# A change to a kernel

A Trainium2 kernel in raw Bass. Each change is traced through the code before it is run; then its result is given, and at the end why.

## The kernel

This version passes the check below. Parts that the changes do not touch are left out, as marked.

~~~python
from contextlib import ExitStack
import concourse.bass as bass
from concourse import mybir
F32 = mybir.dt.float32
F32R = mybir.dt.float32r
ALU = mybir.AluOpType
ACT = mybir.ActivationFunctionType
P = 128
EPS = 1e-5
NOBODY = 1e9
SLOT_TILE = 256
def inside(s, n):
    return not isinstance(s, int) or 0 <= s < n
def wait(eng, sem, count):
    if not isinstance(count, int) or count > 0:
        eng.wait_ge(sem, count)
def hold(pool, scratch, held, step, *waits):
    for sem, count in waits:
        wait(pool, sem, count)
    wait(pool, held, step)
    pool.tensor_tensor(scratch[:, 0:1], scratch[:, 1:2], scratch[:, 1:2], ALU.add).then_inc(held, 1)
# ... lines 22 to 27 left out
def layernorm_scales(pool, consts, moments, var, minus_mean, rstd, offset, ordered, s, ready):
    pool.tensor_tensor(var[:, :], moments[:, :, 1], consts[:, EPSILON, :], ALU.add)
    pool.tensor_tensor(minus_mean[:, :], moments[:, :, 0], consts[:, MINUS_ONE, :], ALU.mult).then_inc(ordered, 1)
# ... lines 31 to 33 left out
    pool.tensor_tensor(offset[:, :], minus_mean[:, :], rstd[:, :], ALU.mult).then_inc(ready, 1)
# ... lines 35 to 44 left out
def landed_of_four(s, p, dmas=1):
    return (s - p + 4) * (4 * dmas)
# ... lines 47 to 54 left out
def first_pass(nc, x, attn_w, mix, decay, first, ident, tri, ones, ffn_w, shared_biases, gate_w, gate_b, experts,
               region_start, numbers, limits, tile_slots, land_base, expert_w, w_split, gates, count, tile_of, x1_dram,
               shared_y, slots_x, expert_biases, eye, own_rows, own_s):
    SEQS, T, C = x.shape
    SUBS = T // P
# ... lines 60 to 64 left out
    TILES = tile_slots.shape[1]
# ... lines 66 to 77 left out
    with ExitStack() as ctx:
# ... lines 79 to 82 left out
        def sem(name):
            return ctx.enter_context(nc.semaphore(f"f_{name}"))
# ... lines 85 to 96 left out
        on = sb("on", [P, SUBS, C])
# ... lines 98 to 103 left out
        tile_no = sb("tile_no", [P, TILES])
        land_s = sb("land_base", [1, TILES])
# ... lines 106 to 182 left out
        assert TILES * E + max(E * LIMITS, ROW) <= SUBS * C
# ... lines 184 to 186 left out
        began, ended, at_tile = (room[:, :, :].rearrange("p j c -> p (j c)")[:, 0:TILES * E]
                                 .rearrange("p (t e) -> p t e", e=E) for room in (xn, *x_in))
        expert_no = sb("expert_no", [1, TILES])
        same_as = sb("same_as", [1, TILES])
        w_raw = sb("w_raw", [P, HALF_W])
        w_high = sb("w_high", [P, HALF_W], F32R)
        number = sb("number", [P, TILES])
        unused = sb("unused", [P, TILES])
# ... lines 195 to 255 left out
        y_stored = [sem(f"y_stored{half}") for half in range(2)]
# ... lines 257 to 289 left out
        def _(sp):
# ... lines 291 to 308 left out
            sp.dma_start(tile_no[:, :], tile_slots.to_broadcast([P, TILES])).then_inc(consts_in, 16)
            sp.dma_start(land_s[:, :], land_base).then_inc(consts_in, 16)
# ... lines 311 to 313 left out
            def clear_tails():
# ... lines 315 to 317 left out
                for e in range(E):
                    clear(sp.value_load(free_slot[0:1, e:e + 1], min_val=e * REGION, max_val=(e + 1) * REGION - TILE))
            def store_y(s, half):
                sp.wait_ge(y_read, 2 * s + half + 1)
                at = (s * 2 + half) * (T // 2)
                sp.dma_start(by_tiles(shared_y[bass.ds(at, T // 2), :]), y[half][:, :, :]).then_inc(y_stored[half], 16)
            def body(i, par):
                if isinstance(i, int) and i == END - 1:
# ... lines 326 to 347 left out
                if inside(n, SEQS) and not (isinstance(n, int) and n < 2):
                    wait(sp, xn_ready, n - 1)
                    sp.dma_start(x_in[par][:, :, :], by_tiles(x[n, :, :])).then_inc(x_loaded[par], 16)
                if inside(i, SEQS):
                    half = i % 2 if isinstance(i, int) else par
# ... lines 353 to 373 left out
            for p in range(2):
                sp.wait_ge(x1_stored[p], 16 * (SEQS // 2))
                sp.wait_ge(y_stored[p], 16 * SEQS)
                sp.wait_ge(sent[p], 16 * 2 * SUBS * (SEQS // 2))
        @block.tensor
        def _(pe):
            pe.wait_ge(first_consts_in, 16 * 3)
            def turn(s):
# ... lines 382 to 384 left out
                wait(pe, on_ready, min(s - 1, SEQS) if isinstance(s, int) else s - 1)
# ... lines 386 to 389 left out
            def kvr(s, c, chunks):
# ... lines 391 to 398 left out
                for part, hi, lo in ((HERE, z_hi[:, 0, :], z_lo[:, 0, :]),
# ... lines 400 to 403 left out
                    if isinstance(s, int) and s == 0:
# ... lines 405 to 413 left out
            def project(s):
# ... lines 415 to 417 left out
                if isinstance(s, int) and s == 0:
                    pe.wait_ge(wo_lo_ready, 1)
                wait(pe, zlo_ready, min(s + 2, SEQS) if isinstance(s, int) else s + 2)
# ... lines 421 to 440 left out
            def route(s, p):
# ... lines 442 to 444 left out
                if isinstance(s, int) and s == 0:
# ... lines 446 to 459 left out
            def inner(s, p, q):
                if not inside(s, SEQS):
                    return
                if q == 0:
                    pe.wait_ge(flo_ready, 2 * s + 2)
                    if isinstance(s, int) and s == 0:
# ... lines 466 to 475 left out
            def outer(s, half):
                if not inside(s, SEQS):
                    return
                if half == 0:
                    pe.wait_ge(hlo_ready, (s + 1) * Q)
                    if isinstance(s, int) and s == 0:
                        pe.wait_ge(w2_lo_ready, 1)
                    pe.wait_ge(counts_read, min(s + 2, SEQS) if isinstance(s, int) else s + 2)
# ... lines 484 to 513 left out
        def _(act):
# ... lines 515 to 542 left out
            def high(s):
# ... lines 544 to 547 left out
                if not isinstance(s, int) or s > 0:
# ... lines 549 to 600 left out
            def read_y(s, half):
# ... lines 602 to 604 left out
                if not isinstance(s, int) or s > 0:
                    act.wait_ge(y_stored[half], 16 * s)
# ... lines 607 to 649 left out
        def _(dve):
# ... lines 651 to 681 left out
            def scans(s, c):
# ... lines 683 to 685 left out
                dve.tensor_tensor(ekv[c][:, :], ek[c][:, :], v_ps[:, :], ALU.mult).then_inc(ekv_ready, 1)
                dve.tensor_tensor(num[c][:, :], eku[c][:, :], v_ps[:, :], ALU.mult).then_inc(v_used, 1)
                wait(dve, bd_ready, 2 * s + c - 1)
                dve.tensor_tensor_scan(b_sum[c][:, 1:T + 1], ew[:, c:c + 1].to_broadcast([P, T]), ek[c][:, :],
                                       0.0, ALU.mult, ALU.add)
                dve.wait_ge(ekv_ready, 2 * s + c + 1)
                dve.tensor_tensor_scan(a_sum[c][:, 1:T + 1], ew[:, c:c + 1].to_broadcast([P, T]), ekv[c][:, :],
                                       0.0, ALU.mult, ALU.add).then_inc(scans_ready, 1)
            def denominator(s, c):
# ... lines 695 to 698 left out
                dve.scalar_tensor_tensor(out=den[c][:, :], in0=er[c][:, :], scalar=1.0, in1=den[c][:, :],
                                         op0=ALU.add, op1=ALU.mult).then_inc(den_ready, 1)
# ... lines 701 to 705 left out
            def gate(s, c, n):
# ... lines 707 to 710 left out
                dve.tensor_tensor(g[c][:, :], num[c][:, :], den[c][:, :], ALU.mult).then_inc(g_ready, 1)
# ... lines 712 to 724 left out
            def product(s, q):
# ... lines 726 to 729 left out
                dve.scalar_tensor_tensor(out=h[q][:, :], in0=h3_ps[:, :], scalar=bias[:, 1, q:q + 1],
                                         in1=act_h[q % 2][:, :], op0=ALU.add, op1=ALU.mult).then_inc(h_ready, 1)
            def by_rows(v, n):
                return v[:, None, :].to_broadcast([P, SUBS, n])
            def add_gate_bias(s):
# ... lines 735 to 737 left out
                dve.tensor_tensor(lg[:, :, :], logits_ps[:, :, 0:E], by_rows(gate_bias, E), ALU.add).then_inc(ranking, 1)
            def add_low_logits(s, p):
# ... lines 740 to 742 left out
                dve.tensor_tensor(lg[:, :, :], lg[:, :, :], logits_ps[:, :, E:2 * E], ALU.add).then_inc(ranking, 1)
                dve.wait_ge(ranking, s * RANK_STEPS + 2)
                dve.tensor_tensor(shift[:, 0:1], lg[:, 0, 0:1], logits_ps[:, 0, 0:1], ALU.add)
            def rank_experts(s):
# ... lines 747 to 765 left out
                dve.tensor_tensor(mask[:, SUBS:2 * SUBS, :], chosen[:, :, 0, :], chosen[:, :, 1, :], ALU.add)\
                    .then_inc(mask_ready, 1)
            def read_counts(s):
# ... lines 769 to 771 left out
                dve.tensor_tensor(pos[:, :, :], rank_ps, by_rows(count, E), ALU.add).then_inc(placing, 1)
                dve.wait_ge(prob_ready, s + 1)
                dve.tensor_reduce(prob_sum[:, :], prob[:, :, :], mybir.AxisListType.X, ALU.add).then_inc(placing, 1)
                dve.wait_ge(placing, s * PLACE_STEPS + 2)
                dve.tensor_tensor(count[:, :], count[:, :], total_ps, ALU.add).then_inc(counts_read, 1)
            def place(s, p):
# ... lines 778 to 783 left out
                dve.tensor_tensor(picked[:, :, :, :], chosen[:, :, :, :],
                                  pos[:, :, None, :].to_broadcast([P, SUBS, 2, E]), ALU.mult)
                then(dve.reciprocal(gate_of[:, :, 0], prob_sum[:, :]), 3)
                dve.tensor_reduce(slot[:, :, :], picked[:, :, :, :], mybir.AxisListType.X, ALU.add)
                then(dve.tensor_tensor(gate_of[:, :, 1], prob[:, :, 1], gate_of[:, :, 0], ALU.mult), 4)
                then(dve.tensor_tensor(weighed[:, :, :, :], chosen[:, :, :, :],
                                       gate_of[:, :, :, None].to_broadcast([P, SUBS, 2, E]), ALU.mult), 5)
                wait(dve, sent[p], landed(s - 2, p, 2 * SUBS))
                dve.tensor_copy(at[p][:, :, :], slot[:, :, :])
                dve.tensor_copy(xf[p][:, :, C + 2], gate_of[:, :, 1])
                dve.tensor_tensor(xf[p][:, :, C + 3], gate_of[:, :, 0], gate_of[:, :, 1], ALU.subtract)
                dve.tensor_tensor(gates[:, tiles, 0:E], weighed[:, :, 0, :], weighed[:, :, 1, :], ALU.add)\
                    .then_inc(placing, 1)
                dve.wait_ge(numbered, s + 1)
                dve.tensor_copy(xf[p][:, :, C + 1], slot[:, :, 0]).then_inc(at_ready, 1)
            def low_w(s):
                if not inside(s, SEQS):
                    return
                dve.wait_ge(w_hi_ready, s + 1)
                dve.tensor_tensor(w_raw[:, :].bitcast(F32R), w_raw[:, :], w_high[:, :].bitcast(F32), ALU.subtract)\
                    .then_inc(w_lo_ready, 1)
            def tile_slots_out():
                done = [0]
                def then(ins):
                    done[0] += 1
                    ins.then_inc(tiling, 1)
                    dve.wait_ge(tiling, done[0])
                dve.wait_ge(turned, SEQS)
                dve.memset(ends[:, 0:1], 0.0)
                dve.memset(one[:, :], 1.0)
                then(dve.tensor_tensor(tokens_of[:, :], count[:, :], region_s[:, :], ALU.subtract))
                then(dve.tensor_tensor(over[:, :, :], tokens_of[:, :, None].to_broadcast([P, E, LIMITS]),
                                       limits_s[:, None, :].to_broadcast([P, E, LIMITS]), ALU.is_gt))
                then(dve.tensor_reduce(used[:, :], over[:, :, :], mybir.AxisListType.X, ALU.add))
                then(dve.tensor_scalar(used[:, :], used[:, :], float(SLOT_TILE), None, ALU.mult))
                then(dve.tensor_tensor_scan(ends[:, 1:E + 1], one[:, :].to_broadcast([P, E]), used[:, :], 0.0, ALU.mult,
                                            ALU.add))
                slots_at = tile_no[:, :, None].to_broadcast([P, TILES, E])
                dve.tensor_tensor(began[:, :, :], slots_at, ends[:, None, 0:E].to_broadcast([P, TILES, E]), ALU.is_ge)
                then(dve.tensor_tensor(ended[:, :, :], slots_at, ends[:, None, 1:E + 1].to_broadcast([P, TILES, E]),
                                       ALU.is_ge))
                then(dve.tensor_tensor(at_tile[:, :, :], began[:, :, :], ended[:, :, :], ALU.subtract))
                then(dve.tensor_tensor(shift[:, :], region_s[:, :], ends[:, 0:E], ALU.subtract))
                then(dve.tensor_tensor(began[:, :, :], shift[:, None, :].to_broadcast([P, TILES, E]),
                                       tile_no[:, :, None].to_broadcast([P, TILES, E]), ALU.add))
                then(dve.tensor_tensor(at_tile[:, :, :], at_tile[:, :, :], began[:, :, :], ALU.mult))
                dve.tensor_reduce(number[:, :], at_tile[:, :, :], mybir.AxisListType.X, ALU.add)
                then(dve.tensor_scalar(unused[:, :], ended[:, :, E - 1], float(E * REGION), None, ALU.mult))
                then(dve.tensor_tensor(tile_of["start"][:, :], number[:, :], unused[:, :], ALU.add))
                then(dve.tensor_reduce(number[:, :], ended[:, :, :], mybir.AxisListType.X, ALU.add))
                then(dve.tensor_scalar(expert_no[:, :], number[0:1, :], float(E - 1), None, ALU.min))
                dve.tensor_copy(tile_of["slot"][:, :], tile_of["start"][0:1, :])
                dve.tensor_copy(tile_of["expert"][:, :], expert_no[:, :])
# ... lines 837 to 848 stand in the diff
                moments_x(i + 1, 1 - par)
                f_low(i - 2, par, 1)
                aggregate(LN_X, i + 1, 1 - par)
                scans(i, 0)
                add_gate_bias(i - 2)
                moments_o(i - 1, 1 - par)
                add_low_logits(i - 2, par)
                aggregate(LN_O, i - 1, 1 - par)
                rank_experts(i - 2)
                denominator(i, 0)
                invert(i, 0, slice(0, T // 2))
                read_counts(i - 2)
                invert(i, 0, slice(T // 2, T))
                gate(i, 0, 2)
                place(i - 2, par)
                product(i - 2, 0)
                scans(i, 1)
                moments_x1(i - 1, 1 - par)
                product(i - 2, 1)
                aggregate(LN_X1, i - 1, 1 - par)
                low_w(i)
                product(i - 2, 2)
                denominator(i, 1)
                low(i + 1)
                invert(i, 1, slice(0, T))
                gate(i, 1, 3)
                if isinstance(i, int) and i == SEQS + 1:
                    dve.wait_ge(counts_read, SEQS)
                    dve.tensor_copy(free_slot[:, :], count[0:1, :]).then_inc(free_ready, 1)
            def mix_part(part, c, by):
                for which in (K, V, R):
                    last = dve.tensor_scalar(w_mixed[:, which, part, :], w_all[:, which, c, :], by[:, which, c:c + 1], None,
                                             ALU.mult)
                last.then_inc(mixed_ready, 1)
            def low_part(part):
                dve.wait_ge(whi_ready, (HERE, REST, SHIFT).index(part) + 1)
                dve.tensor_tensor(w_lo[:, :, part, :], w_mixed[:, :, part, :], words(w_hi[:, :, part, :]), ALU.subtract)\
                    .then_inc(wlo_ready, 1)
            dve.wait_ge(mix_in, 16)
            dve.tensor_scalar(unmix, mix_c, -1.0, 1.0, ALU.mult, ALU.add).then_inc(mixes_ready, 1)
            dve.wait_ge(mixes_ready, 1)
            dve.tensor_tensor(both, mix_c, unmix, ALU.add).then_inc(mixes_ready, 1)
            moments_x(0, 0)
            aggregate(LN_X, 0, 0)
            dve.wait_ge(mixes_ready, 2)
# ... lines 894 to 902 left out
            dve.tensor_scalar(u[:, :], first_c[:, :], 1.0 / T, None, ALU.mult).then_inc(u_ready, 1)
# ... lines 904 to 915 left out
        def _(pool):
# ... lines 917 to 933 left out
            def running_sums(s, c):
# ... lines 935 to 937 left out
                pool.tensor_tensor(num[c][:, :], num[c][:, :], a_sum[c][:, 0:T], ALU.add)
                wait(pool, g_ready, 2 * s + c - 1)
                pool.tensor_tensor(den[c][:, :], b_sum[c][:, 0:T], eku[c][:, :], ALU.add).then_inc(bd_ready, 1)
# ... lines 941 to 946 left out
            def add_x(s, p):
# ... lines 948 to 953 left out
                pool.tensor_tensor(x1[p][:, :, :], on[:, :, :], x_res[p][:, :, :], ALU.add).then_inc(x1_ready, 1)
# ... lines 955 to 967 left out
            def body(i, par):
# ... lines 969 to 971 left out
                if isinstance(i, int) and i == SEQS:
# ... lines 973 to 994 left out
def expert_tiles(nc, tiles, parts, slots, dst, weights, own_s, out_biases, tile_of, gates, ahead):
    C = dst.shape[1]
    ROW = slots.shape[1]
    CC, SUBS = C // P, SLOT_TILE // P
# ... lines 999 to 1005 left out
    TOKENS = dst.shape[0] - 2 * T
    with ExitStack() as ctx:
        def sb(label, shape, dt=F32):
            return ctx.enter_context(nc.sbuf_tensor(f"e_{label}", shape, dt))
        def psum(label, shape):
            return ctx.enter_context(nc.psum_tensor(f"e_{label}", shape, F32))
        def sem(label):
            return ctx.enter_context(nc.semaphore(f"e_{label}"))
        eye = ahead["eye"]
        w13_all = [[sb(f"w13_{q}{p}", [P, 2 * PART + (2 * parts if q == parts - 1 else 0)], F32R) for q in range(parts)]
                   for p in range(2)]
        w2_all = [sb(f"w2_{p}", [P, 2 * W2], F32R) for p in range(2)]
        x_in = [sb(f"x_in{p}", [P, SUBS, ROW]) for p in range(4)]
        z_hi = [sb(f"z_hi{p}", [P, CC, T], F32R) for p in range(2)]
        z_lo = [sb(f"z_lo{p}", [P, CC, T], F32R) for p in range(2)]
        act_h = [sb(f"act_h{q}", [P, T]) for q in range(parts)]
        h = [sb(f"h{p}", [P, parts, T]) for p in range(2)]
        h_hi = [sb(f"h_hi{p}", [P, parts, T], F32R) for p in range(2)]
        h_lo = [sb(f"h_lo{p}", [P, parts, T], F32R) for p in range(2)]
        y = [sb(f"y{p}", [P, SUBS, C]) for p in range(4)]
        own = sb("own", [P, tiles, SUBS])
        spare_row = [sb(f"spare_row{p}", [P, SUBS]) for p in range(2)]
        first_too = sb("first_too", [P, SUBS])
        more = sb("more", [P, SUBS])
        gate = [sb(f"gate{p}", [P, SUBS]) for p in range(4)]
        row_at = [sb(f"row_at{p}", [P, SUBS], mybir.dt.uint32) for p in range(4)]
        scratch = sb("scratch", [P, 2])
        b_raw = sb("b_raw", [G, C])
        b_low = sb("b_low", [G, C], F32R)
        turn_ps = [psum(f"turn_ps{p}", [P, CC, T]) for p in range(2)]
        h_ps = [psum(f"h_ps{q}", [P, 2, T]) for q in range(parts)]
        y_ps = [psum(f"y_ps{p}", [P, SUBS, C]) for p in range(2)]
        b_in = sem("b_in")
        b_split = sem("b_split")
        gates_split = sem("gates_split")
        own_ready = sem("own_ready")
        w13_loaded = [[sem(f"w13_loaded{q}{p}") for q in range(parts)] for p in range(2)]
        w2_loaded = [sem(f"w2_loaded{p}") for p in range(2)]
        x_loaded = [sem(f"x_loaded{p}") for p in range(4)]
        turned = sem("turned")
        zhi_ready = sem("zhi_ready")
        zlo_ready = sem("zlo_ready")
        h13_done = sem("h13_done")
        silu_ready = sem("silu_ready")
        h_ready = sem("h_ready")
        hhi_ready = sem("hhi_ready")
        hlo_ready = sem("hlo_ready")
        y_done = sem("y_done")
        y_read = sem("y_read")
        y_stored = [sem(f"y_stored{p}") for p in range(4)]
        rows_ordered = sem("rows_ordered")
        rows_read = sem("rows_read")
        scratch_ready = sem("scratch_ready")
        held = sem("held")
        block = ctx.enter_context(nc.Block())
        LOOP = (4, 4 * ((tiles - 4) // 4))
        HI, LO = range(2)
        def words(ap):
            return ap.bitcast(F32)
        def w13(p, q, part):
            return w13_all[p % 2][q][:, part * PART:(part + 1) * PART].rearrange("p (a b n) -> p a b n", a=2, b=CC)
        def w2(p, part):
            return w2_all[p % 2][:, part * W2:(part + 1) * W2].rearrange("p (a n) -> p a n", a=parts)
        def bias(p, which, q):
            at = 2 * PART + which * parts + q
            return words(w13_all[p % 2][parts - 1][:, at:at + 1])
        def load_w(eng, n, *loads):
            e = eng.value_load(tile_of["expert"][0:1, bass.ds(n, 1)], min_val=0, max_val=E - 1)
            changed = eng.value_load(tile_of["new"][0:1, bass.ds(n, 1)], min_val=0, max_val=1)
            for to, at, done, waits in loads:
                for sem, count in waits:
                    wait(eng, sem, count)
                eng.dma_start(words(to[:, :]), weights[:, bass.ds(e * W_ALL + at, to.shape[1])], cond=changed)\
                    .then_inc(done, 16)
        @block.sync
        def _(sp):
            def load_x(n, p):
                if not inside(n, tiles):
                    return
                at = sp.value_load(tile_of["slot"][0:1, bass.ds(n, 1)], min_val=0, max_val=slots.shape[0] - T)
                wait(sp, turned, n - 3)
                wait(sp, rows_read, n - 3)
                sp.dma_start(x_in[p][:, :, :], slots[bass.ds(at, T), :].rearrange("(p j) c -> p j c", p=P))\
                    .then_inc(x_loaded[p], 16)
            def body(i, par):
                if isinstance(i, int) and i == 0:
                    sp.dma_start(b_raw[:, :], out_biases).then_inc(b_in, 16)
                if isinstance(i, int) and i == 3:
                    sp.wait_ge(b_split, 2)
                    for rows, low in ((slice(G, 2 * G), words(ahead["b_out"][0:G, :])), (slice(2 * G, 3 * G), words(b_low[:, :]))):
                        sp.dma_start(words(ahead["b_out"][rows, :]), low).then_inc(ahead["b_ready"], 16)
                load_x(i + 4, par)
                n = i + 4 if isinstance(i, int) and i < 0 else i + 2
                if inside(n, tiles) and not (isinstance(i, int) and i in (-2, -1)):
                    p = par % 2
                    load_w(sp, n, (w13_all[p][0], 0, w13_loaded[p][0], ((h13_done, (n - 2) * parts + 1),)),
                           (w13_all[p][1], 2 * PART, w13_loaded[p][1], ((h13_done, (n - 1) * parts), (h_ready, (n - 1) * parts))))
            steps_by_four(sp, body, -4, *LOOP, tiles)
            for p in range(4):
                sp.wait_ge(y_stored[p], 16 * SUBS * ((tiles + 3 - p) // 4))
        @block.tensor
        def _(pe):
            def turn(s, p):
                if not inside(s, tiles):
                    return
                pe.wait_ge(x_loaded[p], landed_of_four(s, p))
                wait(pe, zlo_ready, s - 1)
                for c in range(CC):
                    for j in range(SUBS):
                        last = pe.transpose(turn_ps[p % 2][:, c, j * P:(j + 1) * P],
                                            x_in[p][:, j, c * P:(c + 1) * P], eye[:, :])
                last.then_inc(turned, 1)
            def inner(s, p, q):
                if not inside(s, tiles):
                    return
                if q == 0:
                    pe.wait_ge(zlo_ready, s + 1)
                pe.wait_ge(w13_loaded[p % 2][q], landed(s, p % 2))
                wait(pe, h_ready, (s - 1) * parts + q + 1)
                for which in range(2):
                    n = 0
                    for c in range(CC):
                        for part, z in ((HI, z_hi), (HI, z_lo), (LO, z_hi)):
                            last = pe.matmul(h_ps[q][:, which, :], w13(p, q, part)[:, which, c, :],
                                             z[p % 2][:, c, :], start=(n == 0), stop=(n == 5))
                            n += 1
                last.then_inc(h13_done, 1)
            def outer(s, p):
                if not inside(s, tiles):
                    return
                pe.wait_ge(hlo_ready, s + 1)
                pe.wait_ge(w2_loaded[p % 2], landed(s, p % 2))
                wait(pe, y_read, s - 1)
                for j in range(SUBS):
                    n = 0
                    for q in range(parts):
                        for a, part in ((h_hi, HI), (h_lo, HI), (h_hi, LO)):
                            last = pe.matmul(y_ps[p % 2][:, j, :], a[p % 2][:, q, j * P:(j + 1) * P],
                                             w2(p, part)[:, q, :], start=(n == 0), stop=(n == 3 * parts - 1))
                            n += 1
                last.then_inc(y_done, 1)
            def body(i, par):
                for q in range(parts):
                    inner(i, par, q)
                turn(i + 2, (par + 2) % 4)
                outer(i - 1, (par + 3) % 4)
            steps_by_four(pe, body, -2, *LOOP, tiles + 1)
        @block.scalar
        def _(act):
            def high(s, p):
                if not inside(s, tiles):
                    return
                act.wait_ge(turned, s + 1)
                wait(act, h13_done, (s - 1) * parts)
                act.activation(z_hi[p % 2][:, :, :], turn_ps[p % 2][:, :, :], ACT.Copy).then_inc(zhi_ready, 1)
            def silu(s, p, q):
                if not inside(s, tiles):
                    return
                act.wait_ge(h13_done, s * parts + q + 1)
                if q == 0:
                    act.wait_ge(w13_loaded[p % 2][parts - 1], landed(s, p % 2))
                act.activation(act_h[q][:, :], h_ps[q][:, 0, :], ACT.Silu, bias=bias(p, 0, q)).then_inc(silu_ready, 1)
            def h_high(s, p):
                if not inside(s, tiles):
                    return
                act.wait_ge(h_ready, (s + 1) * parts)
                wait(act, y_done, s - 1)
                act.activation(h_hi[p % 2][:, :, :], h[p % 2][:, :, :], ACT.Copy).then_inc(hhi_ready, 1)
            def body(i, par):
                if inside(i, tiles):
                    load_w(act, i, (w2_all[par % 2], 2 * W13 + 2 * parts, w2_loaded[par % 2], ((y_done, i - 1),)))
                for q in range(parts):
                    silu(i, par, q)
                high(i + 2, (par + 2) % 4)
                h_high(i, par)
            steps_by_four(act, body, -2, *LOOP, tiles)
        @block.vector
        def _(dve):
            dve.tensor_tensor(own[:, :, :], tile_of["start"][:, :, None].to_broadcast([P, tiles, SUBS]),
                              own_s[:, None, :].to_broadcast([P, tiles, SUBS]), ALU.add).then_inc(own_ready, 1)
            for p in range(2):
                dve.tensor_scalar(spare_row[p][:, :], own_s[:, :], float(TOKENS + p * T), None, ALU.add)\
                    .then_inc(own_ready, 1)
            dve.wait_ge(own_ready, 3)
            def low(s, p):
                if inside(s, tiles):
                    dve.wait_ge(zhi_ready, s + 1)
                    dve.tensor_tensor(z_lo[p % 2][:, :, :], turn_ps[p % 2][:, :, :], words(z_hi[p % 2][:, :, :]),
                                      ALU.subtract).then_inc(zlo_ready, 1)
            def product(s, p, q):
                if not inside(s, tiles):
                    return
                dve.wait_ge(silu_ready, s * parts + q + 1)
                dve.scalar_tensor_tensor(out=h[p % 2][:, q, :], in0=h_ps[q][:, 1, :], scalar=bias(p, 1, q),
                                         in1=act_h[q][:, :], op0=ALU.add, op1=ALU.mult).then_inc(h_ready, 1)
            def h_low(s, p):
                if not inside(s, tiles):
                    return
                dve.wait_ge(hhi_ready, s + 1)
                dve.tensor_tensor(h_lo[p % 2][:, :, :], h[p % 2][:, :, :], words(h_hi[p % 2][:, :, :]), ALU.subtract)\
                    .then_inc(hlo_ready, 1)
            def read_y(s, p):
                if not inside(s, tiles):
                    return
                dve.wait_ge(y_done, s + 1)
                wait(dve, y_stored[p], landed_of_four(s - 4, p, SUBS))
                wait(dve, rows_read, s + 1)
                for j in range(SUBS):
                    last = dve.tensor_scalar(y[p][:, j, :], y_ps[p % 2][:, j, :], gate[p][:, j:j + 1], None, ALU.mult)
                last.then_inc(y_read, 1)
            def read_rows(s, p):
                if not inside(s, tiles):
                    return
                def then(ins, n):
                    ins.then_inc(rows_ordered, 1)
                    dve.wait_ge(rows_ordered, s * 2 + n)
                dve.wait_ge(x_loaded[p], landed_of_four(s, p))
                wait(dve, y_read, s - 3)
                wait(dve, y_stored[p], landed_of_four(s - 4, p, SUBS))
                then(dve.tensor_tensor(first_too[:, :], own[:, bass.ds(s, 1), :].rearrange("p a j -> p (a j)"),
                                       x_in[p][:, :, C + 1], ALU.is_equal), 1)
                dve.tensor_tensor(row_at[p][:, :], spare_row[p % 2][:, :], x_in[p][:, :, C], ALU.min)
                then(dve.tensor_tensor(more[:, :], first_too[:, :], x_in[p][:, :, C + 3], ALU.mult), 2)
                dve.tensor_tensor(gate[p][:, :], more[:, :], x_in[p][:, :, C + 2], ALU.add).then_inc(rows_read, 1)
            def split_biases():
                b_hi = ahead["b_out"][0:G, :]
                dve.wait_ge(b_in, 16)
                dve.tensor_copy(b_hi, b_raw[:, :]).then_inc(b_split, 1)
                dve.wait_ge(b_split, 1)
                dve.tensor_tensor(b_low[:, :], b_raw[:, :], words(b_hi), ALU.subtract).then_inc(b_split, 1)
            def split_gates():
                g_hi, g_lo, again = (ahead["gates"][:, :, n * G:(n + 1) * G] for n in range(3))
                dve.tensor_copy(g_hi, gates[:, :, :]).then_inc(gates_split, 1)
                dve.wait_ge(gates_split, 1)
                dve.tensor_tensor(g_lo, gates[:, :, :], words(g_hi), ALU.subtract)
                dve.tensor_copy(words(again), words(g_hi))
            def body(i, par):
                read_y(i - 2, (par + 2) % 4)
                read_rows(i, par)
                for q in range(parts):
                    product(i, par, q)
                low(i + 2, (par + 2) % 4)
                h_low(i, par)
                if isinstance(i, int) and i == 2:
                    split_biases()
                if isinstance(i, int) and i == 3:
                    split_gates()
            steps_by_four(dve, body, -2, *LOOP, tiles + 2)
        @block.gpsimd
        def _(pool):
            def send(s, p):
# ... lines 1257 to 1267 stand in the diff
                for j in range(SUBS):
                    pool.indirect_dma_start(out=dst[:, :],
                                            out_offset=bass.IndirectOffsetOnAxis(ap=row_at[p][:, j:j + 1], axis=0),
                                            in_=y[p][:, j, :], in_offset=None, compute_op=ALU.add)\
                        .then_inc(y_stored[p], 16)
            pool.memset(scratch[:, :], 0.0).then_inc(scratch_ready, 1)
            pool.wait_ge(scratch_ready, 1)
            def body(i, par):
                send(i - 2, (par + 2) % 4)
            steps_by_four(pool, body, 0, *LOOP, tiles + 2)
def combine(nc, acc_dram, x1_dram, ahead, out):
    C = acc_dram.shape[1]
    SUBS = 4
    T = SUBS * P
    tiles = out.shape[0] // T
    gates = ahead["gates"]
    G = gates.shape[2]
    DEPTH = 4
    with ExitStack() as ctx:
        def sb(label, shape, dt=F32):
            return ctx.enter_context(nc.sbuf_tensor(f"c_{label}", shape, dt))
        def sem(label):
            return ctx.enter_context(nc.semaphore(f"c_{label}"))
        eye, b_out, b_ready = (ahead[n] for n in ("eye", "b_out", "b_ready"))
        minus_half = sb("minus_half", [P, SUBS])
        gt = [sb(f"gt{p}", [G, T], F32R) for p in range(2)]
        acc = [sb(f"acc{p}", [P, SUBS, C]) for p in range(DEPTH)]
        x1 = [sb(f"x1{p}", [P, SUBS, C]) for p in range(DEPTH)]
        normal = [sb(f"normal{p}", [P, SUBS, C]) for p in range(2)]
        res = [sb(f"res{p}", [P, SUBS, C]) for p in range(DEPTH)]
        stats = [sb(f"stats{p}", [P, SUBS, 6]) for p in range(2)]
        moments = [sb(f"moments{p}", [P, SUBS, 2]) for p in range(2)]
        var = [sb(f"var{p}", [P, SUBS]) for p in range(2)]
        minus_mean = [sb(f"minus_mean{p}", [P, SUBS]) for p in range(2)]
        rstd = [sb(f"rstd{p}", [P, SUBS]) for p in range(2)]
        offset = [sb(f"offset{p}", [P, SUBS]) for p in range(2)]
        gt_ps = [ctx.enter_context(nc.psum_tensor(f"c_gt_ps{p}", [P, T], F32)) for p in range(2)]
        b_ps = [ctx.enter_context(nc.psum_tensor(f"c_b_ps{p}", [P, SUBS, C], F32)) for p in range(2)]
        x1_loaded = [sem(f"x1_loaded{p}") for p in range(DEPTH)]
        half_ready = sem("half_ready")
        acc_loaded = [sem(f"acc_loaded{p}") for p in range(DEPTH)]
        gt_turned = sem("gt_turned")
        gt_ready = sem("gt_ready")
        b_done = sem("b_done")
        summed = sem("summed")
        stats_ready = sem("stats_ready")
        moments_ready = sem("moments_ready")
        var_ready = sem("var_ready")
        rstd_ready = sem("rstd_ready")
        offset_ready = sem("offset_ready")
        normed = sem("normed")
        res_ready = sem("res_ready")
        stored = [sem(f"stored{p}") for p in range(DEPTH)]
        block = ctx.enter_context(nc.Block())
        def rows(dram, i):
# ... lines 1323 to 1381 left out
        def _(dve):
            def add(s):
# ... lines 1384 to 1386 left out
                dve.tensor_tensor(here[:, :, :], b_ps[s % 2][:, :, :], here[:, :, :], ALU.add).then_inc(summed, 1)
# ... lines 1388 to 1397 left out
                dve.tensor_scalar(minus_mean[s % 2][:, :], moments[s % 2][:, :, 0], -1.0, None, ALU.mult)
                dve.tensor_scalar(var[s % 2][:, :], moments[s % 2][:, :, 1], EPS, None, ALU.add)\
                    .then_inc(var_ready, 1)
            for i in range(tiles):
                add(i)
        @block.gpsimd
        def _(pool):
            pool.memset(minus_half[:, :], -0.5).then_inc(half_ready, 1)
            pool.wait_ge(half_ready, 1)
            def inverse_std(s):
# ... lines 1408 to 1414 left out
                pool.tensor_tensor(offset[s % 2][:, :], minus_mean[s % 2][:, :], rstd[s % 2][:, :], ALU.mult)\
                    .then_inc(offset_ready, 1)
            def add_x1(s):
# ... lines 1418 to 1422 left out
                pool.tensor_tensor(res[s % DEPTH][:, :, :], normal[s % 2][:, :, :],
                                   x1[s % DEPTH][:, :, :], ALU.add).then_inc(res_ready, 1)
# ... lines 1425 to 1427 left out
def sandwich(nc, x, attn_w, mix, decay, first, ident, tri, ones, limits, experts, region_start, tile_slots, land_base, own_rows,
             ffn_w, expert_biases, shared_biases, gate_w, gate_b, out_biases, numbers, out):
    B, T, C = x.shape
    TOKENS = B * T
# ... lines 1432 to 1434 left out
    TILES = (2 * TOKENS + E * (SLOT_TILE - 1)) // SLOT_TILE
    assert TILES == tile_slots.shape[1]
# ... lines 1437 to 1439 left out
    sum_y = nc.dram_tensor("sum_y", (TOKENS + 2 * SLOT_TILE, C), F32, kind="Internal").ap()
    w_split = nc.dram_tensor("w_split", (P, E * W_ALL), F32, kind="Internal").ap()
    tokens = "b t c -> (b t) c"
    with ExitStack() as ctx:
        def sb(label, shape, dt=F32):
            return ctx.enter_context(nc.sbuf_tensor(label, shape, dt))
        NT = TOKENS // P
        gates = sb("gates", [P, NT, E + 1])
        count = sb("count", [P, E])
        eye = sb("eye", [P, P])
        own_s = sb("own_rows_s", [P, SLOT_TILE // P])
        tile_of = {"expert": sb("tile_expert", [1, TILES], mybir.dt.int32),
                   "slot": sb("tile_slot", [1, TILES], mybir.dt.int32), "start": sb("tile_start", [P, TILES]),
                   "new": sb("tile_new", [1, TILES], mybir.dt.int32), "land": sb("tile_land", [1, TILES], mybir.dt.int32)}
        shared_at = E * EXPERT_W
        first_pass(nc, x, attn_w, mix, decay, first, ident, tri, ones, ffn_w[:, shared_at:COLS], shared_biases,
                   gate_w, gate_b, experts, region_start, numbers, limits, tile_slots, land_base,
                   ffn_w[:, 0:shared_at], w_split, gates, count, tile_of, x1_dram, sum_y, slots_x, expert_biases,
                   eye, own_rows, own_s)
        ahead = {"eye": eye, "b_out": sb("c_b_out", [3 * (E + 1), C], F32R),
                 "gates": sb("c_gates", [P, NT, 3 * (E + 1)], F32R), "b_ready": ctx.enter_context(nc.semaphore("c_b_ready"))}
        expert_tiles(nc, TILES, 2, slots_x, sum_y, w_split, own_s, out_biases, tile_of, gates, ahead)
        combine(nc, sum_y, x1_dram.rearrange(tokens), ahead, out.rearrange(tokens))
def kernel(**inputs):
    import numpy as _np
    import concourse.bacc as _bacc
    from concourse import mybir as _mybir
    from concourse.bass_utils import run_bass_kernel_spmd as _run
    def get(name):
        return _np.asarray(inputs["L0_" + name])
    def chunked(w):
        n, m = w.shape
        return w.T.reshape(m // 128, 128, n).transpose(1, 0, 2)
    def columns(v):
        return v.reshape(-1, 128).T
    w1, w3, w2 = get("ffn_w1"), get("ffn_w3"), get("ffn_w2")
    def by_parts(a, b):
        both = _np.stack([chunked(a), chunked(b)], 1)
        return both.reshape(128, 2, both.shape[2], -1, 128).transpose(0, 3, 1, 2, 4).reshape(128, -1)
    ffn = [w for e in range(w1.shape[0]) for w in (by_parts(w1[e], w3[e]), chunked(w2[e]).reshape(128, -1))]
    ffn += [chunked(get(n)).reshape(128, -1) for n in ("ffn_ws1", "ffn_ws3", "ffn_ws2")]
    tokens, slot_tile = get("attn_x").shape[0] * get("attn_x").shape[1], SLOT_TILE
    arrays = {
        "x": get("attn_x"),
        "attn_w": _np.stack([chunked(get(n)) for n in ("attn_Wk", "attn_Wv", "attn_Wr", "attn_Wo")], 1),
        "mix": _np.stack([columns(get(n)) for n in ("attn_mix_k", "attn_mix_v", "attn_mix_r")], 1),
        "decay": columns(get("attn_spatial_decay")),
        "first": columns(get("attn_spatial_first")),
        "ident": _np.eye(128, dtype=_np.float32),
        "tri": _np.triu(_np.ones((128, 128), _np.float32), 1),
        "ones": _np.ones((128, 128), _np.float32),
        "land_base": (_np.arange(3, 3 + (2 * tokens + 8 * (slot_tile - 1)) // slot_tile) // 4
                      * (16 * slot_tile // 128)).astype(_np.float32)[None],
        "limits": _np.arange(0, tokens, slot_tile, dtype=_np.float32)[None],
        "experts": _np.arange(8, dtype=_np.float32)[None],
        "ffn_w": _np.concatenate(ffn, 1),
        "expert_biases": _np.stack([_np.stack([columns(b[e]) for b in (get("ffn_b1"), get("ffn_b3"))], 1)
                                    .reshape(128, 4) for e in range(w1.shape[0])], 1),
        "shared_biases": _np.stack([columns(get("ffn_bs1")), columns(get("ffn_bs3"))], 1),
        "gate_w": chunked(get("ffn_gate_w")),
        "gate_b": get("ffn_gate_b")[None],
        "numbers": _np.arange(tokens, dtype=_np.float32).reshape(-1, 128).T,
        "tile_slots": _np.arange(0, 2 * tokens + 8 * (slot_tile - 1) - slot_tile + 1, slot_tile, dtype=_np.float32)[None],
        "own_rows": _np.arange(slot_tile, dtype=_np.float32).reshape(128, -1),
        "region_start": (_np.arange(8, dtype=_np.float32) * (tokens + 512))[None],
        "out_biases": _np.concatenate([get("ffn_b2"), get("ffn_bs2")[None]], 0),
    }
    nc = _bacc.Bacc("TRN2", target_bir_lowering=False, num_devices=1)
    args = {}
    for name in arrays:
        a = arrays[name] = _np.ascontiguousarray(arrays[name])
        args[name] = nc.dram_tensor(name, a.shape, _mybir.dt.from_np(a.dtype), kind="ExternalInput").ap()
    args["out"] = nc.dram_tensor("out", arrays["x"].shape, _mybir.dt.float32, kind="ExternalOutput").ap()
    sandwich(nc, **args)
    r = _run(nc, [arrays], core_ids=[0])
    return r.results[0]["out"]
~~~

## The check

Each version is built for the chip and then run in the instruction-level simulator with its race detector on. The run must end, and the outputs must be finite and agree with the reference within bounds. A version can fail by a data race, a semaphore race, a deadlock, NaN or inf, wrong values, a read of memory that it has not written, or a refusal by the build. The simulator fills memory that was never written with NaN and refuses most reads of bytes that still belong to an earlier tile.

## Change 1, to the kernel above

~~~diff
--- before.py
+++ after.py
@@ -837,12 +837,12 @@
                 dve.memset(tile_of["new"][:, 0:2], 1)
                 dve.tensor_tensor(tile_of["new"][:, 2:TILES], expert_no[:, 2:TILES], expert_no[:, 0:TILES - 2],
                                   ALU.not_equal)
-                dve.tensor_copy(tile_of["land"][:, 0:5], land_s[:, 0:5])
+                dve.tensor_copy(tile_of["land"][:, 0:1], land_s[:, 0:1])
                 then(dve.tensor_tensor(same_as[:, 1:TILES], expert_no[:, 1:TILES], expert_no[:, 0:TILES - 1],
                                        ALU.is_equal))
-                dve.scalar_tensor_tensor(out=tile_of["land"][:, 5:TILES], in0=same_as[:, 5:TILES],
-                                         scalar=-16.0 * (SLOT_TILE // P), in1=land_s[:, 5:TILES], op0=ALU.mult,
-                                         op1=ALU.add)
+                for tiles, less in ((slice(1, 5), 16.0 * (SLOT_TILE // P) - 1), (slice(5, TILES), 16.0 * (SLOT_TILE // P))):
+                    dve.scalar_tensor_tensor(out=tile_of["land"][:, tiles], in0=same_as[:, tiles], scalar=-less,
+                                             in1=land_s[:, tiles], op0=ALU.mult, op1=ALU.add)
             def body(i, par):
                 product(i - 3, 3)
                 f_low(i - 2, par, 0)
@@ -1257,11 +1257,9 @@
                 if not inside(s, tiles):
                     return
                 before = (p + 3) % 4
-                if isinstance(s, int) and s < 2:
-                    wait(pool, y_stored[before], landed_of_four(s - 1, before, SUBS))
-                else:
+                if not isinstance(s, int) or s > 0:
                     pool.wait_ge(y_stored[before], pool.value_load(tile_of["land"][0:1, bass.ds(s, 1)],
-                                                                   min_val=16 * SUBS,
+                                                                   min_val=1,
                                                                    max_val=16 * SUBS * (tiles // 4 + 1)))
                 hold(pool, scratch, held, s, (y_read, s + 1),
                      (y_stored[(p + 2) % 4], landed_of_four(s - 2, (p + 2) % 4, SUBS)))
~~~

### Trace

1. The hunks, in order.
 - Hunk 1a: the copy from `land_s` into `tile_of["land"]` shrinks from columns 0:5 to column 0:1.
 - Hunk 1b: one `scalar_tensor_tensor` over columns 5:TILES becomes two, over 1:5 (scalar -31.0) and 5:TILES (scalar -32.0). Both read `same_as` and `land_s` and write `tile_of["land"]`. The names `tiles` and `less` are new locals.
 - Hunk 2: in `send`, the constant wait on `y_stored[before]` for s = 1 goes. Every s > 0 now waits for the loaded `land[s]`, and `min_val` drops from 32 to 1. Step s = 0 waits for nothing there.

2. Contents of `land_s`. The host array is `arange(3, ...) // 4 * (16 * 256 // 128)`. Element n is (n+3)//4 * 32, which gives 0, 32, 32, 32, 32, 64, 64, 64, 64, 96. `landed_of_four(s-1, before, 2)` is (s-1-before+4)*8: s = 1 gives 32, s = 4 gives (3-3+4)*8 = 32, and s = 5 gives 64. The base is therefore the full count of tile s-1 on its own semaphore. Column 0 is 0 and is no longer loaded by any `send`, since s = 0 skips it.

3. Values after the change. For n in 1..4, a different expert gives 32, and the same expert gives 32 - 31 = 1. For n = 5, same expert gives 64 - 32 = 32, as before. All are small integers, exact in the fp32 ALU. The bounds hold too: 1 is not below `min_val=1`, and 32 is below `16 * SUBS * (tiles // 4 + 1)`.

4. Is `same_as[:, 1:5]` written before it is read? The line `then(dve.tensor_tensor(same_as[:, 1:TILES], ...))` writes 1:TILES and `then` waits on `tiling` before the two new instructions are issued. `land_s` comes by DMA, and the old copy already read its columns 0:5 from this place. The three writes to `land` cover 0:1, 1:5 and 5:TILES, which are disjoint and complete. None needs an order against another. This closes.

5. Legality and scoping. The operands are [1, 4] and [1, TILES-5] SBUF slices on partition 0, with an fp32 immediate and an int32 output. This is the same form as the removed instruction, and all start in one quadrant. The name `tiles` becomes local to `tile_slots_out`, whose printed lines use it nowhere else; `place` is a different function. The reads of `land` lie in the next pass's block, as for the old writes. No name fault appears.

6. What orders `send` now, by hand. The scatters of one tile are two DMAs, j = 0 and j = 1, each `.then_inc(y_stored[p], 16)`, with no wait between them.
 - s = 0: `before` = 3, no wait. `hold` waits for `y_read` ≥ 1; its other count is (-2-2+4)*8 = 0 and is skipped. Two DMAs then add to `y_stored[0]`, 32 in all.
 - s = 1, same expert: Pool waits for `y_stored[0]` ≥ 1. `hold`'s count for tile -1 is (-1-3+4)*8 = 0, skipped.
 - s = 2, same expert: Pool waits for `y_stored[1]` ≥ 1, then `hold` waits for `y_stored[0]` ≥ 32.
 - s = 5, same expert: Pool waits for `y_stored[0]` ≥ 32.
 - The last steps read the unchanged formula of columns 5:TILES.

7. Do tiles s-1 and s now collide in `dst`? Within one expert the routed token rows differ. Padding rows go to `spare_row[p % 2]`, and adjacent tiles use different parities. Tiles s and s-2 share a parity, and `hold` waits for the full count of s-2: s = 2 waits for `y_stored[0]` ≥ 32, s = 3 for `y_stored[1]` ≥ 32. With a different expert the full 32 is awaited, and this matters because accumulates into one row lose additions when both are in flight. Earlier tiles follow from the s-2 chain and `hold` of preceding steps: tile 0 is complete before the scatter of tile 2, so before that of tile 3. Addresses are therefore safe, and neither a DRAM race nor lost sums follows.

8. Can `y[p]` or `row_at[p]` be overwritten early? `read_y` and `read_rows` wait for `landed_of_four(s - 4, p, SUBS)`, which is unchanged. For s = 4 that is 32 on `y_stored[0]`, both scatters of tile 0. This closes.

9. Can the wait for 1 hang? Tile s-1's scatters were issued by Pool earlier, and they raise the semaphore by 32 in the end, so 1 is always reached. No deadlock.

10. Which increment meets the wait for 1? At s = 1 two DMAs with no completion order between them both raise `y_stored[0]` from 0. The Trainium skill's "DMA: Bandwidth & Descriptors" states that on SWDGE all 16 engines post their own +1, that only the full count says anything about landed data, and that two DMAs in flight on one semaphore fill each other's counts. It also says two DMAs through one engine are not ordered. The value 1 can thus come from scatter j = 0 or from scatter j = 1. At whole-DMA granularity the first 16 may equally belong to either.

11. Does the old form show the same ambiguity? A count of 32 for s in 1..4 needs both scatters, so all increments are required. At s = 5, the count 32 on `y_stored[0]` needs both scatters of tile 0. Tile 4's scatters follow Pool's wait for the full count of tile 2, and tile 2's own issue followed `y_stored[0]` ≥ 32. They cannot supply any part of the first 32. The old reduced value is therefore a boundary between ordered groups, and the new value 1 falls inside an unordered group. The final SP waits also use whole counts per semaphore.

12. Is the value 1 really taken? It needs `same_as` = 1 at some n in 1..4, that is, two adjacent tiles of one expert among the first five. `region_start` and `limits` allow up to `tokens` per expert, and a tile holds 256 slots. Any first expert with more than 256 routed tokens puts tile 1 on the same expert. The size of x is not printed, but the loop and region sizes point to several tiles per expert.

13. Does the ambiguity change any value? No: step 7 shows that nothing needs ordering by this wait, so a plain numerical comparison would hold. The check, however, fails a wait that different increments can meet. Whether the detector treats Pool's DMAs on one queue as completing in order, which would make j = 0 the only one to meet it, nothing printed settles.

14. Weighing. Initialisation, bounds, legality, progress and DRAM addresses all close. What stays open is the wait for `y_stored[before]` ≥ 1 at s = 1, with the two scatters of tile 0 both in flight on that semaphore. The forecast is a semaphore race there, with a pass as the alternative.

Verdict before the run: it fails with a semaphore race (chance of passing: 35 in 100).

### Result

The version failed with a semaphore race.

~~~text
SemaphoreRace: Pool (I-8222) waits for semaphore $219 e_y_stored0 >= 1, which can be met by Pool (I-8207) (incremented it to 16) and also by Pool (I-8210) (incremented it to 32): on hardware the wait may pass after either.
~~~

## Trying a fix

Steps 10 and 11 found this fault: `e_y_stored0 >= 1` is step 6's wait at s = 1, and I-8207 and I-8210, reaching 16 and 32, are tile 0's unordered scatters. Step 7 needs no order there, so the repair subtracts the full 32 and waits for 0.

~~~diff
--- before.py
+++ after.py
@@ -841,7 +841,7 @@
                 then(dve.tensor_tensor(same_as[:, 1:TILES], expert_no[:, 1:TILES], expert_no[:, 0:TILES - 1],
                                        ALU.is_equal))
-                for tiles, less in ((slice(1, 5), 16.0 * (SLOT_TILE // P) - 1), (slice(5, TILES), 16.0 * (SLOT_TILE // P))):
-                    dve.scalar_tensor_tensor(out=tile_of["land"][:, tiles], in0=same_as[:, tiles], scalar=-less,
-                                             in1=land_s[:, tiles], op0=ALU.mult, op1=ALU.add)
+                dve.scalar_tensor_tensor(out=tile_of["land"][:, 1:TILES], in0=same_as[:, 1:TILES],
+                                         scalar=-16.0 * (SLOT_TILE // P), in1=land_s[:, 1:TILES], op0=ALU.mult,
+                                         op1=ALU.add)
             def body(i, par):
                 product(i - 3, 3)
@@ -1260,5 +1260,5 @@
                 if not isinstance(s, int) or s > 0:
                     pool.wait_ge(y_stored[before], pool.value_load(tile_of["land"][0:1, bass.ds(s, 1)],
-                                                                   min_val=1,
+                                                                   min_val=0,
                                                                    max_val=16 * SUBS * (tiles // 4 + 1)))
                 hold(pool, scratch, held, s, (y_read, s + 1),
~~~

For tiles 1 to 4 of the same expert, `land` becomes 32 - 32 = 0, so the wait counts no increment of either scatter; a changed expert still gives 32. From tile 5 on the values stay. The rows of adjacent tiles differ, and `hold` still waits for tile s-2. The new risk is a loaded count of 0: the build may refuse it, or the detector may object to increments that such a wait leaves unordered. That risk is moderate, as the wait asks for nothing. Chance of passing: 77 in 100.

The patched version passed the check.

The pass confirms that a loaded count of 0 is accepted by the build and the detector, and it agrees with step 7 that the same-expert case needs no wait there; the patched version was not run on a chip. The patch cures the fault and keeps the overlap the change wanted. It gives up only the wait for a first increment. That the rows of adjacent tiles differ rests partly on left-out routing lines.

## Why change 1 failed

The check's message gives the deciding rule: increments that no order separates must not both be able to meet one wait. The Trainium skill's "DMA: Bandwidth & Descriptors" supports it: DMAs in flight are unordered, and only the full count shows landed data. Before the change, columns 1 to 4 kept 32, which needs both scatters.

A chip would likely be unharmed (not run). With one expert the token rows differ, spare rows differ by parity, and `hold` waits for tile s-2 in full, so nothing depends on which scatter meets the 1.

The trace in hindsight. The forecast was right, and for the real cause. Steps 10 and 11 decided it, and both hold. Step 2 is wrong in one phrase: column 0 is not "no longer" loaded, since the old `send` took the constant for s < 2 and never loaded it either; nothing rests on this.

Step 13's open doubt is settled: the detector does not credit queue order between the two scatters. Step 12's question is settled too, since the message shows that the loaded value really is 1. Step 7 rested on left-out routing lines for the claim that rows within one expert differ; the patched version passes with no wait on tile s-1 there, which agrees with it.

To carry over. When a computed threshold on a semaphore raised by unordered DMAs in flight is lowered, check that every value it can take is either 0, where no order is needed, or the full count of a group of DMAs, with every later increment ordered after the wait or after that group's increments. A value inside a group of unordered DMAs on that semaphore can be met by any of them, even if no data depends on the wait.
